# First full version of a hand-synchronised MetaFormer block: channel-norm attention over 256-pixel images, then a top-2 mixture-of-experts FFN, with shared PSUM banks and a pipelined expert loop

A Trainium2 kernel in raw Bass, reviewed for correctness before it was run.

## The reference

~~~python
import numpy as np
import jax
import jax.numpy as jnp
def _softmax(x, axis=-1):
    return jax.nn.softmax(x, axis=axis)
def _gelu(x):
    return jax.nn.gelu(x, approximate=True)
def _silu(x):
    return jax.nn.silu(x)
def _sigmoid(x):
    return jax.nn.sigmoid(x)
def _layernorm(x, axis=-1, eps=1e-05):
    m = jnp.mean(x, axis=axis, keepdims=True)
    v = jnp.var(x, axis=axis, keepdims=True)
    return (x - m) / jnp.sqrt(v + eps)
def _scatter_add(tgt, idx, src, axis=0):
    return tgt.at[idx].add(src)
def _segment_sum(src, seg, n):
    return jax.ops.segment_sum(src, seg, n)
kernel_name = 'mk_metaformer_d1_conv_nchw256_r4_3e5cf8'
def setup_inputs(seed: int=0):
    np.random.seed(seed)
    _w = jnp.asarray
    def _rec_inputs():
        import jax
        import jax.numpy as jnp
        _gk = jax.random.key(seed)
        x = -0.0002928 + 1 * jax.random.normal(jax.random.fold_in(_gk, 1), (4, 64, 16, 16), jnp.float32)
        return x
    x = _rec_inputs()
    def _L0_conv_setup():
        import jax, jax.numpy as jnp
        import numpy as np
        B, C, H, W = (4, 64, 16, 16)
        D = 16
        key = jax.random.key(seed)
        ks = jax.random.split(key, 7)
        s_in = 1.0 / np.sqrt(C)
        return {'x': jax.random.normal(ks[0], (B, C, H, W), dtype=jnp.float32), 'wq': jax.random.uniform(ks[1], (D, C), jnp.float32, -s_in, s_in), 'bq': jax.random.uniform(ks[2], (D,), jnp.float32, -s_in, s_in), 'wk': jax.random.uniform(ks[3], (D, C), jnp.float32, -s_in, s_in), 'bk': jax.random.uniform(ks[4], (D,), jnp.float32, -s_in, s_in), 'wv': jax.random.uniform(ks[5], (C, C), jnp.float32, -s_in, s_in), 'bv': jax.random.uniform(ks[6], (C,), jnp.float32, -s_in, s_in)}
    _L0_conv_all = _L0_conv_setup()
    _L0_conv_in = {k: v for k, v in _L0_conv_all.items() if k in ('wq', 'bq', 'wk', 'bk', 'wv', 'bv')}
    del _L0_conv_all
    def _L0_ffn_setup():
        import jax, jax.numpy as jnp
        import numpy as np
        TOP_K = 2
        LN_EPS = 1e-05
        key = jax.random.key(seed)
        ks = jax.random.split(key, 8)
        B, S, D, E, H = (16, 256, 64, 8, 256)
        x = jax.random.normal(ks[0], (B, S, D), dtype=jnp.float32)
        Wr = jax.random.normal(ks[1], (D, E), dtype=jnp.float32) * 0.1
        br = jnp.zeros((E,), dtype=jnp.float32)
        ln_g = jnp.ones((E, D), dtype=jnp.float32)
        ln_b = jnp.zeros((E, D), dtype=jnp.float32)
        W1 = jax.random.normal(ks[2], (E, D, H), dtype=jnp.float32) * (1.0 / np.sqrt(D))
        b1 = jnp.zeros((E, H), dtype=jnp.float32)
        W2 = jax.random.normal(ks[3], (E, H, D), dtype=jnp.float32) * (1.0 / np.sqrt(H))
        b2 = jnp.zeros((E, D), dtype=jnp.float32)
        return {'x': x, 'Wr': Wr, 'br': br, 'ln_g': ln_g, 'ln_b': ln_b, 'W1': W1, 'b1': b1, 'W2': W2, 'b2': b2}
    _L0_ffn_all = _L0_ffn_setup()
    _L0_ffn_in = {k: v for k, v in _L0_ffn_all.items() if k in ('Wr', 'br', 'ln_g', 'ln_b', 'W1', 'b1', 'W2', 'b2')}
    del _L0_ffn_all
    return {'x': x, 'L0_conv_wq': _L0_conv_in['wq'], 'L0_conv_bq': _L0_conv_in['bq'], 'L0_conv_wk': _L0_conv_in['wk'], 'L0_conv_bk': _L0_conv_in['bk'], 'L0_conv_wv': _L0_conv_in['wv'], 'L0_conv_bv': _L0_conv_in['bv'], 'L0_ffn_Wr': _L0_ffn_in['Wr'], 'L0_ffn_br': _L0_ffn_in['br'], 'L0_ffn_ln_g': _L0_ffn_in['ln_g'], 'L0_ffn_ln_b': _L0_ffn_in['ln_b'], 'L0_ffn_W1': _L0_ffn_in['W1'], 'L0_ffn_b1': _L0_ffn_in['b1'], 'L0_ffn_W2': _L0_ffn_in['W2'], 'L0_ffn_b2': _L0_ffn_in['b2']}
def reference(x, L0_conv_wq, L0_conv_bq, L0_conv_wk, L0_conv_bk, L0_conv_wv, L0_conv_bv, L0_ffn_Wr, L0_ffn_br, L0_ffn_ln_g, L0_ffn_ln_b, L0_ffn_W1, L0_ffn_b1, L0_ffn_W2, L0_ffn_b2):
    import jax
    import jax.numpy as jnp
    def _L0_conv_ref(x, wq, bq, wk, bk, wv, bv):
        import jax, jax.numpy as jnp
        import numpy as np
        B, C, H, W = (4, 64, 16, 16)
        D = 16
        b, c, h, w = x.shape
        xf = x.reshape(b, c, h * w)
        q = jnp.einsum('dc,bcn->bnd', wq, xf) + bq
        k = jnp.einsum('dc,bcn->bdn', wk, xf) + bk[:, None]
        v = jnp.einsum('oc,bcn->bon', wv, xf) + bv[:, None]
        attn = jax.nn.softmax(jnp.einsum('bnd,bdm->bnm', q, k), axis=-1)
        out = jnp.einsum('bcm,bnm->bcn', v, attn)
        return out.reshape(b, c, h, w)
    def _L0_ffn_ref(x, Wr, br, ln_g, ln_b, W1, b1, W2, b2):
        import jax, jax.numpy as jnp
        import numpy as np
        TOP_K = 2
        LN_EPS = 1e-05
        B, S, D = x.shape
        N = B * S
        xt = x.reshape(N, D)
        logits = xt @ Wr + br
        probs = jax.nn.softmax(logits, axis=-1)
        top_p, top_idx = jax.lax.top_k(probs, TOP_K)
        weights = top_p / top_p.sum(axis=-1, keepdims=True)
        mu = xt.mean(axis=-1, keepdims=True)
        var = ((xt - mu) ** 2).mean(axis=-1, keepdims=True)
        xn = (xt - mu) * jax.lax.rsqrt(var + LN_EPS)
        xe = xn[None, :, :] * ln_g[:, None, :] + ln_b[:, None, :]
        h = jax.nn.gelu(jnp.einsum('end,edh->enh', xe, W1) + b1[:, None, :], approximate=False)
        y = jnp.einsum('enh,ehd->end', h, W2) + b2[:, None, :]
        y_tok = jnp.transpose(y, (1, 0, 2))
        sel = jnp.take_along_axis(y_tok, top_idx[:, :, None], axis=1)
        out = (weights[:, :, None] * sel).sum(axis=1)
        return out.reshape(B, S, D)
    def _gn(v, G=32, eps=1e-05):
        B_, C_, H_, W_ = v.shape
        g = v.reshape(B_, G, C_ // G, H_, W_)
        m = jnp.mean(g, axis=(2, 3, 4), keepdims=True)
        s = jnp.var(g, axis=(2, 3, 4), keepdims=True)
        return ((g - m) / jnp.sqrt(s + eps)).reshape(v.shape)
    def _ln_c(v, eps=1e-06):
        m = jnp.mean(v, axis=1, keepdims=True)
        s = jnp.var(v, axis=1, keepdims=True)
        return (v - m) / jnp.sqrt(s + eps)
    def _ln_t(v, eps=1e-05):
        m = jnp.mean(v, axis=-1, keepdims=True)
        s = jnp.var(v, axis=-1, keepdims=True)
        return (v - m) / jnp.sqrt(s + eps)
    def _to_tokens(v):
        B_, C_, H_, W_ = v.shape
        return v.reshape(B_, C_, H_ * W_).transpose(0, 2, 1)
    def _from_tokens(t, like):
        B_, C_, H_, W_ = like.shape
        return t.transpose(0, 2, 1).reshape(B_, C_, H_, W_)
    x = x + _L0_conv_ref(_ln_c(x), L0_conv_wq, L0_conv_bq, L0_conv_wk, L0_conv_bk, L0_conv_wv, L0_conv_bv)
    t = _to_tokens(x)
    t = t + _L0_ffn_ref(_ln_t(t), L0_ffn_Wr, L0_ffn_br, L0_ffn_ln_g, L0_ffn_ln_b, L0_ffn_W1, L0_ffn_b1, L0_ffn_W2, L0_ffn_b2)
    x = _from_tokens(t, x)
    return x
_drawn_inputs = setup_inputs
def setup_inputs(seed=0):
    import zlib
    import numpy as np
    out = dict(_drawn_inputs(seed))
    spreads = {'L0_ffn_br': (0.0, 0.1),
     'L0_ffn_ln_g': (1.0, 0.2),
     'L0_ffn_ln_b': (0.0, 0.1),
     'L0_ffn_b1': (0.0, 0.1),
     'L0_ffn_b2': (0.0, 0.1)}
    factors = {}
    for name, (base, spread) in spreads.items():
        noise = np.random.default_rng([zlib.crc32(name.encode()), seed]).standard_normal(out[name].shape)
        drawn = base * np.exp(spread * noise) if base else spread * noise
        out[name] = jnp.asarray(drawn.astype(out[name].dtype))
    for name, factor in factors.items():
        out[name] = (out[name] * factor).astype(out[name].dtype)
    return out
~~~

## The kernel

A first version; none has passed the check yet.

The kernel computes the whole block on one core with explicit semaphores, treating the four images as two halves of 512 tokens so that the engines overlap. Attention folds the query and key projections into one augmented 65×65 matrix and gets the softmax row sum from a ones column in V. The FFN evaluates all eight experts densely. It uses fp16 high/low splits for near-fp32 matmuls and gates each expert's output with tanh-derived top-2 weights. The eight PSUM banks are reused from stage to stage, and the expert loop runs layer 2 a few units behind layer 1 through a four-slot ring.

~~~python
from contextlib import ExitStack
import concourse.bass as bass
from concourse import mybir
F32 = mybir.dt.float32
F16 = mybir.dt.float16
U32 = mybir.dt.uint32
ALU = mybir.AluOpType
ACT = mybir.ActivationFunctionType
AX_X = mybir.AxisListType.X
P = 128
IMAGES, C, PIX = 4, 64, 256
D = 16
E, HID = 8, 256
HALVES = 2
IMG = IMAGES // HALVES
TOK = IMG * PIX
TILES = TOK // P
PT = PIX // P
J = HID // P
UNITS = E * J
CA = C + 1
EPS_C, EPS_T = 1e-6, 1e-5
SX = 2.0 ** 8
SW = 2.0 ** 8
SG = 2.0 ** -8
RING = 4
FFN_LOADS = 9
LAG = 3
def cast_on_act(g):
    return g % 4 != 3
def sub_on_pool(g):
    return g % 2 == 1
def count(which, g):
    return sum(1 for i in range(g + 1) if which(i))
def build_block(nc, x, wq, bq, wk, bk, wv, bv, wr, br, ln_g, ln_b, w1, b1, w2, b2, out):
    with ExitStack() as ctx:
        def sb(name, shape, dt=F32):
            return ctx.enter_context(nc.sbuf_tensor(name, shape, dt))
        def sem(name):
            return ctx.enter_context(nc.semaphore(name))
        banks = ctx.enter_context(nc.psum_tensor("banks", [P, 8, 512], F32))
        BK = [[banks[:, 4 * h + i, :] for i in range(4)] for h in range(HALVES)]
        ps_xT = [BK[h][0][:, 0:TILES * C].rearrange("p (t c) -> p t c", t=TILES) for h in range(HALVES)]
        ps_xn = [BK[h][1] for h in range(HALVES)]
        ps_G = [BK[h][2] for h in range(HALVES)]
        ps_V = [BK[h][3][:, 0:TILES * C].rearrange("p (t c) -> p t c", t=TILES) for h in range(HALVES)]
        ps_S = [[BK[h][i].rearrange("p (t m) -> p t m", t=PT) for i in range(IMG)] for h in range(HALVES)]
        ps_PT = [[BK[h][2 + i] for i in range(IMG)] for h in range(HALVES)]
        ps_O = [BK[h][0].rearrange("p (t c) -> p t c", t=TILES) for h in range(HALVES)]
        ps_F = [BK[h][1] for h in range(HALVES)]
        ps_L = [BK[h][2][:, 0:TILES * E].rearrange("p (t e) -> p t e", t=TILES) for h in range(HALVES)]
        ps_wT = [BK[h][3] for h in range(HALVES)]
        ps_B2 = [BK[h][2][:, 0:TILES * C].rearrange("p (t c) -> p t c", t=TILES) for h in range(HALVES)]
        ps_z = [BK[0][0], BK[0][1]]
        ps_y = [BK[0][2 + i].rearrange("p (t c) -> p t c", t=TILES) for i in range(2)]
        ps_out = [BK[1][h] for h in range(HALVES)]
        ps_AT = BK[0][0][0:CA, 0:CA]
        ps_WvT = BK[0][1][0:CA, 0:C]
        ps_gb = BK[0][2][:, 0:2 * E]
        ps_b1 = BK[0][3][:, 0:2 * UNITS].rearrange("p (k j e) -> p k j e", k=2, j=J)
        X = sb("X", [C, IMAGES, PIX])
        WqA = sb("WqA", [D, CA])
        WkA = sb("WkA", [D, CA])
        WvA = sb("WvA", [C, CA])
        WrF = sb("WrF", [P, E])
        WrS = sb("WrS", [P, E], F16)
        brB = sb("brB", [P, E])
        GB = sb("GB", [2 * E, P])
        gT = sb("gT", [P, 2 * E])
        b1R = sb("b1R", [E, HID])
        b1C = sb("b1C", [P, 2, J, E])
        b1S = sb("b1S", [P, J, E])
        b2F = sb("b2F", [E, C])
        b2S = sb("b2S", [E, C])
        W1F = sb("W1F", [P, E, HID])
        W1G = sb("W1G", [P, E, HID])
        W1S = sb("W1S", [P, E, J, P], F16)
        W2F = sb("W2F", [P, E, J, C])
        W2S = sb("W2S", [P, E, J, 2, C], F16)
        ident = sb("ident", [P, P])
        iota = sb("iota", [P, E])
        half = sb("half", [P, 2 * TILES])
        AT = sb("AT", [CA, CA])
        WvT = sb("WvT", [CA, C])
        def both(name, shape, dt=F32):
            return [sb(f"{name}{h}", shape, dt) for h in range(HALVES)]
        xT = both("xT", [P, TILES, C])
        st = both("st", [P, TILES, 6])
        mv = both("mv", [P, TILES, 2])
        base1 = both("base1", [P, TILES])
        rs1 = both("rs1", [P, TILES])
        XnT = both("XnT", [P, TILES, CA])
        XN = both("XN", [CA, TOK])
        GS = both("GS", [CA, TOK])
        VT = both("VT", [P, TILES, CA])
        nmax = both("nmax", [P, TILES])
        PR = both("PR", [P, TILES, PIX])
        PTs = both("PTs", [P, IMG, PT, PIX])
        rsum = both("rsum", [P, TILES])
        T = both("T", [P, TILES, C])
        st2 = both("st2", [P, TILES, 6])
        mv2 = both("mv2", [P, TILES, 2])
        base2 = both("base2", [P, 2, TILES])
        rs2 = both("rs2", [P, 2, TILES])
        rs2s = both("rs2s", [P, TILES])
        X2 = both("X2", [P, TILES, 2, C])
        XH = both("XH", [P, TOK], F16)
        XL = both("XL", [P, TOK], F16)
        inv2 = both("inv2", [P, TILES])
        ratio = both("ratio", [P, TILES])
        LG = both("LG", [P, TILES, E])
        top = both("top", [P, TILES, 8])
        topi = both("topi", [P, TILES, 8], U32)
        topf = both("topf", [P, TILES, 2])
        gap = both("gap", [P, TILES])
        th = both("th", [P, TILES])
        wab = both("wab", [P, 2, TILES])
        hot = both("hot", [P, 2, TILES, E])
        gate = both("gate", [P, TILES, E])
        part = both("part", [P, 2, TILES, E])
        gateT = both("gateT", [E, TOK])
        acc = both("acc", [P, TILES, 2, C])
        fin = both("fin", [P, TILES, C])
        OUT = both("OUT", [C, TOK])
        H32 = sb("H32", [P, RING, TOK])
        HH = sb("HH", [P, RING, TOK], F16)
        HL = sb("HL", [P, RING, TOK], F16)
        x_in = [sem(f"x_in{h}") for h in range(HALVES)]
        qkv_in = sem("qkv_in")
        ffn_in = sem("ffn_in")
        w1_in = [sem(f"w1_in{e}") for e in range(E // 2)]
        w2_in = sem("w2_in")
        out_done = [sem(f"out_done{h}") for h in range(HALVES)]
        pool_step = sem("pool_step")
        consts_ready = sem("consts_ready")
        vec_step = sem("vec_step")
        AT_ps = sem("AT_ps")
        WvT_ps = sem("WvT_ps")
        AT_ready = sem("AT_ready")
        WvT_ready = sem("WvT_ready")
        gT_ps = sem("gT_ps")
        gT_ready = sem("gT_ready")
        b1_ps = sem("b1_ps")
        b1_ready = sem("b1_ready")
        b2_ready = sem("b2_ready")
        Wr_ready = sem("Wr_ready")
        W1_scaled = sem("W1_scaled")
        W1_hi = sem("W1_hi")
        W1_ready = sem("W1_ready")
        W2_hi = sem("W2_hi")
        W2_ready = sem("W2_ready")
        xT_ps = sem("xT_ps")
        var1_ready = sem("var1_ready")
        rs1_ready = sem("rs1_ready")
        xnT_ready = sem("xnT_ready")
        xT_copied = sem("xT_copied")
        xn_ps = sem("xn_ps")
        xn_ready = sem("xn_ready")
        G_ps = sem("G_ps")
        G_ready = sem("G_ready")
        V_ps = sem("V_ps")
        V_ready = sem("V_ready")
        S_ps = sem("S_ps")
        nmax_ready = sem("nmax_ready")
        prob_ready = sem("prob_ready")
        PT_ps = sem("PT_ps")
        PT_act = sem("PT_act")
        PT_dve = sem("PT_dve")
        O_ps = sem("O_ps")
        var2_ready = sem("var2_ready")
        rs2_ready = sem("rs2_ready")
        rs2b_ready = sem("rs2b_ready")
        x2_ready = sem("x2_ready")
        F_ps = sem("F_ps")
        XH_ready = sem("XH_ready")
        XL_ready = sem("XL_ready")
        L_ps = sem("L_ps")
        gap_ready = sem("gap_ready")
        th_ready = sem("th_ready")
        gate_ready = sem("gate_ready")
        wT_ps = sem("wT_ps")
        gateT_ready = sem("gateT_ready")
        B2_ps = sem("B2_ps")
        acc_ready = sem("acc_ready")
        z_ready = sem("z_ready")
        h32_ready = sem("h32_ready")
        hh_act = sem("hh_act")
        hh_dve = sem("hh_dve")
        hl_pool = sem("hl_pool")
        hl_dve = sem("hl_dve")
        layer2_done = sem("layer2_done")
        y_used = sem("y_used")
        fin_ready = sem("fin_ready")
        out_ps = sem("out_ps")
        out_ready = sem("out_ready")
        block = ctx.enter_context(nc.Block())
        def wait_hh(eng, g):
            if cast_on_act(g):
                eng.wait_ge(hh_act, count(cast_on_act, g))
            else:
                eng.wait_ge(hh_dve, g + 1 - count(cast_on_act, g))
        def wait_hl(eng, g):
            if sub_on_pool(g):
                eng.wait_ge(hl_pool, count(sub_on_pool, g))
            else:
                eng.wait_ge(hl_dve, g + 1 - count(sub_on_pool, g))
        @block.sync
        def _(sp):
            for h in range(HALVES):
                sp.dma_start(X[:, IMG * h:IMG * (h + 1), :],
                             x[IMG * h:IMG * (h + 1)].rearrange("b c y z -> c b (y z)")).then_inc(x_in[h], 16)
            sp.dma_start(WqA[:, 0:C], wq).then_inc(qkv_in, 16)
            sp.dma_start(WqA[:, C:CA], bq.rearrange("(d a) -> d a", a=1)).then_inc(qkv_in, 16)
            sp.dma_start(WkA[:, 0:C], wk).then_inc(qkv_in, 16)
            sp.dma_start(WkA[:, C:CA], bk.rearrange("(d a) -> d a", a=1)).then_inc(qkv_in, 16)
            sp.dma_start(WvA[:, 0:C], wv).then_inc(qkv_in, 16)
            sp.dma_start(WvA[:, C:CA], bv.rearrange("(d a) -> d a", a=1)).then_inc(qkv_in, 16)
            for k in range(2):
                sp.dma_start(GB[0:E, C * k:C * k + C], ln_g).then_inc(ffn_in, 16)
                sp.dma_start(GB[E:2 * E, C * k:C * k + C], ln_b).then_inc(ffn_in, 16)
                sp.dma_start(WrF[C * k:C * k + C, :], wr).then_inc(ffn_in, 16)
            sp.dma_start(b1R[:, :], b1).then_inc(ffn_in, 16)
            sp.dma_start(b2F[:, :], b2).then_inc(ffn_in, 16)
            sp.dma_start(brB[:, :], br.rearrange("(a e) -> a e", a=1).broadcast_to([P, E])).then_inc(ffn_in, 16)
            for q in range(E // 2):
                for k in range(2):
                    sp.dma_start(W1F[C * k:C * k + C, 2 * q:2 * q + 2, :],
                                 w1[2 * q:2 * q + 2].rearrange("e d h -> d e h")).then_inc(w1_in[q], 16)
                if q == 0:
                    sp.dma_start(W2F[:, :, :, :].rearrange("p e j d -> p e (j d)"),
                                 w2.rearrange("e (p j) d -> p e (j d)", j=J)).then_inc(w2_in, 16)
            for h in range(HALVES):
                sp.wait_ge(out_ready, h + 1)
                sp.dma_start(out[IMG * h:IMG * (h + 1)].rearrange("b c y z -> c b (y z)"),
                             OUT[h][:, :].rearrange("c (b n) -> c b n", b=IMG)).then_inc(out_done[h], 16)
            for h in range(HALVES):
                sp.wait_ge(out_done[h], 16)
        @block.gpsimd
        def _(pool):
            nc.gpsimd.memset(ident[:, :], 0.0).then_inc(pool_step, 1)
            pool.wait_ge(pool_step, 1)
            nc.gpsimd.affine_select(out=ident[:, :], in_=ident[:, :], compare_op=ALU.not_equal, fill=1.0,
                                    base=0, pattern=[[-1, P]], channel_multiplier=1)\
                .then_inc(consts_ready, 1)
            nc.gpsimd.memset(half[:, :], -0.5).then_inc(consts_ready, 1)
            for h in range(HALVES):
                last = nc.gpsimd.memset(XnT[h][:, :, C:CA], 1.0)
            last.then_inc(consts_ready, 1)
            for h in range(HALVES):
                nc.gpsimd.memset(VT[h][:, :, C:CA], 1.0)
                nc.gpsimd.memset(acc[h][:, :, 1, :], 0.0)
            for e in range(E):
                last = nc.gpsimd.memset(iota[:, e:e + 1], float(e))
            last.then_inc(consts_ready, 1)
            for h in range(HALVES):
                pool.wait_ge(var1_ready, h + 1)
                if h == 0:
                    pool.wait_ge(consts_ready, 2)
                nc.gpsimd.tensor_tensor(rs1[h][:, :], base1[h][:, :], half[:, 0:TILES], ALU.pow)\
                    .then_inc(rs1_ready, 1)
            def scale_w1(q):
                pool.wait_ge(w1_in[q], 32)
                if q == 0:
                    pool.wait_ge(gT_ready, 1)
                es = slice(2 * q, 2 * q + 2)
                nc.gpsimd.tensor_tensor(W1G[:, es, :], W1F[:, es, :],
                                        gT[:, es].unsqueeze(2).broadcast_to([P, 2, HID]),
                                        ALU.mult).then_inc(W1_scaled, 1)
            scale_w1(0)
            scale_w1(1)
            for h in range(HALVES):
                pool.wait_ge(var2_ready, h + 1)
                nc.gpsimd.tensor_tensor(rs2[h][:, 0, :], base2[h][:, 0, :], half[:, 0:TILES], ALU.pow)\
                    .then_inc(rs2_ready, 1)
                nc.gpsimd.tensor_tensor(rs2[h][:, 1, :], base2[h][:, 1, :], half[:, 0:TILES], ALU.pow)\
                    .then_inc(rs2b_ready, 1)
            scale_w1(2)
            scale_w1(3)
            for g in range(HALVES * UNITS):
                if sub_on_pool(g):
                    r = g % RING
                    pool.wait_ge(h32_ready, g + 1)
                    wait_hh(pool, g)
                    if g >= RING:
                        pool.wait_ge(layer2_done, g - RING + 1)
                    nc.gpsimd.tensor_tensor(HL[:, r, :], H32[:, r, :], HH[:, r, :], ALU.subtract)\
                        .then_inc(hl_pool, 1)
        @block.scalar
        def _(act):
            act.wait_ge(AT_ps, 1)
            nc.scalar.copy(AT[:, :], ps_AT).then_inc(AT_ready, 1)
            act.wait_ge(WvT_ps, 1)
            nc.scalar.copy(WvT[:, :], ps_WvT).then_inc(WvT_ready, 1)
            for h in range(HALVES):
                act.wait_ge(xn_ps, h + 1)
                nc.scalar.copy(XN[h][:, :], ps_xn[h][0:CA, :]).then_inc(xn_ready, 1)
                act.wait_ge(xnT_ready, h + 1)
                nc.scalar.copy(xT[h][:, :, :], ps_xT[h]).then_inc(xT_copied, 1)
            for h in range(HALVES):
                act.wait_ge(G_ps, h + 1)
                nc.scalar.copy(GS[h][:, :], ps_G[h][0:CA, :]).then_inc(G_ready, 1)
            for h in range(HALVES):
                for i in range(IMG):
                    act.wait_ge(nmax_ready, IMG * h + i + 1)
                    for t in range(PT):
                        k = PT * i + t
                        last = nc.scalar.activation(PR[h][:, k, :], ps_S[h][i][:, t, :], ACT.Exp,
                                                    bias=nmax[h][:, k:k + 1])
                    last.then_inc(prob_ready, 1)
            for h in range(HALVES):
                act.wait_ge(PT_ps, IMG * h + 1)
                nc.scalar.copy(PTs[h][:, 0, :, :], ps_PT[h][0].rearrange("p (t n) -> p t n", t=PT))\
                    .then_inc(PT_act, 1)
            def split_w1(q):
                act.wait_ge(W1_scaled, q + 1)
                for e in range(2 * q, 2 * q + 2):
                    last = nc.scalar.copy(W1S[:, e, :, :], W1G[:, e, :].rearrange("p (m j) -> p j m", j=J))
                last.then_inc(W1_hi, 1)
            split_w1(0)
            act.wait_ge(w2_in, 16)
            nc.scalar.mul(W2S[:, :, :, 0, :], W2F[:, :, :, :], SW).then_inc(W2_hi, 1)
            split_w1(1)
            for h in range(HALVES):
                act.wait_ge(F_ps, h + 1)
                nc.scalar.copy(XH[h][:, :], ps_F[h]).then_inc(XH_ready, 1)
            for h in range(HALVES):
                act.wait_ge(gap_ready, h + 1)
                nc.scalar.activation(th[h][:, :], gap[h][:, :], ACT.Tanh, scale=0.5).then_inc(th_ready, 1)
                act.wait_ge(wT_ps, h + 1)
                nc.scalar.copy(gateT[h][:, :], ps_wT[h][0:E, :]).then_inc(gateT_ready, 1)
            split_w1(2)
            split_w1(3)
            def output(h):
                act.wait_ge(out_ps, h + 1)
                nc.scalar.copy(OUT[h][:, :], ps_out[h][0:C, :]).then_inc(out_ready, 1)
            act.wait_ge(b1_ready, 1)
            for g in range(HALVES * UNITS):
                e, j = (g % UNITS) // J, g % J
                r = g % RING
                if g == UNITS + 8:
                    output(0)
                act.wait_ge(z_ready, g + 1)
                if g >= RING:
                    wait_hl(act, g - RING)
                    act.wait_ge(layer2_done, g - RING + 1)
                if cast_on_act(g):
                    nc.scalar.activation(HH[:, r, :], ps_z[g % 2], ACT.Gelu, bias=b1S[:, j, e:e + 1],
                                         scale=1.0 / (SX * SW)).then_inc(hh_act, 1)
                nc.scalar.activation(H32[:, r, :], ps_z[g % 2], ACT.Gelu, bias=b1S[:, j, e:e + 1],
                                     scale=1.0 / (SX * SW)).then_inc(h32_ready, 1)
            output(1)
        @block.vector
        def _(dve):
            chain = [0]
            def step(ins):
                chain[0] += 1
                ins.then_inc(vec_step, 1)
                dve.wait_ge(vec_step, chain[0])
            def stats(src, s6, m2):
                for t in range(TILES):
                    last = nc.vector.bn_stats(s6[:, t, :], src[:, t, :])
                step(last)
                for t in range(TILES):
                    last = nc.vector.bn_aggr(m2[:, t, :], s6[:, t, :])
                step(last)
            for h in range(HALVES):
                dve.wait_ge(xT_ps, h + 1)
                stats(ps_xT[h], st[h], mv[h])
                nc.vector.tensor_scalar(base1[h][:, :], mv[h][:, :, 1], EPS_C, None, ALU.add)\
                    .then_inc(var1_ready, 1)
            dve.wait_ge(gT_ps, 1)
            nc.vector.tensor_scalar(gT[:, 0:E], ps_gb[:, 0:E], SW, None, ALU.mult)
            nc.vector.tensor_copy(gT[:, E:2 * E], ps_gb[:, E:2 * E]).then_inc(gT_ready, 1)
            for h in range(HALVES):
                dve.wait_ge(rs1_ready, h + 1)
                if h == 0:
                    dve.wait_ge(consts_ready, 3)
                for t in range(TILES):
                    last = nc.vector.tensor_scalar(XnT[h][:, t, 0:C], ps_xT[h][:, t, :], mv[h][:, t, 0:1],
                                                   rs1[h][:, t:t + 1], ALU.subtract, ALU.mult)
                last.then_inc(xnT_ready, 1)
            dve.wait_ge(ffn_in, 16 * FFN_LOADS)
            step(nc.vector.tensor_scalar(WrS[:, :], WrF[:, :], SW, None, ALU.mult))
            nc.vector.scalar_tensor_tensor(out=WrS[C:P, :], in0=WrF[C:P, :], scalar=SW, in1=WrS[C:P, :],
                                           op0=ALU.mult, op1=ALU.subtract).then_inc(Wr_ready, 1)
            nc.vector.tensor_scalar(b2S[:, :], b2F[:, :], 1.0 / SG, None, ALU.mult).then_inc(b2_ready, 1)
            for h in range(HALVES):
                dve.wait_ge(V_ps, h + 1)
                if h == 0:
                    dve.wait_ge(consts_ready, 4)
                nc.vector.tensor_copy(VT[h][:, :, 0:C], ps_V[h]).then_inc(V_ready, 1)
            for h in range(HALVES):
                for i in range(IMG):
                    dve.wait_ge(S_ps, IMG * h + i + 1)
                    nc.vector.tensor_reduce(nmax[h][:, PT * i:PT * i + PT], ps_S[h][i], AX_X, ALU.max,
                                            negate=True).then_inc(nmax_ready, 1)
            for h in range(HALVES):
                dve.wait_ge(PT_ps, IMG * h + 2)
                nc.vector.tensor_copy(PTs[h][:, 1, :, :], ps_PT[h][1].rearrange("p (t n) -> p t n", t=PT))\
                    .then_inc(PT_dve, 1)
            def rest_w1(q):
                dve.wait_ge(W1_hi, q + 1)
                for e in range(2 * q, 2 * q + 2):
                    last = nc.vector.tensor_tensor(W1S[C:P, e, :, :],
                                                   W1G[C:P, e, :].rearrange("p (m j) -> p j m", j=J),
                                                   W1S[C:P, e, :, :], ALU.subtract)
                last.then_inc(W1_ready, 1)
            for h in range(HALVES):
                dve.wait_ge(O_ps, h + 1)
                step(nc.vector.reciprocal(rsum[h][:, :], ps_O[h][:, :, C]))
                dve.wait_ge(xT_copied, h + 1)
                for t in range(TILES):
                    last = nc.vector.scalar_tensor_tensor(out=T[h][:, t, :], in0=ps_O[h][:, t, 0:C],
                                                          scalar=rsum[h][:, t:t + 1], in1=xT[h][:, t, :],
                                                          op0=ALU.mult, op1=ALU.add)
                step(last)
                stats(T[h], st2[h], mv2[h])
                nc.vector.tensor_scalar(base2[h][:, 0, :], mv2[h][:, :, 1], 1.0 + EPS_T, EPS_T * EPS_T,
                                        ALU.mult, ALU.add)
                nc.vector.tensor_scalar(base2[h][:, 1, :], mv2[h][:, :, 1], EPS_T, None, ALU.add)\
                    .then_inc(var2_ready, 1)
            rest_w1(0)
            for h in range(HALVES):
                dve.wait_ge(rs2_ready, h + 1)
                step(nc.vector.tensor_scalar(rs2s[h][:, :], rs2[h][:, 0, :], SX, None, ALU.mult))
                for t in range(TILES):
                    last = nc.vector.tensor_scalar(X2[h][:, t, :, :],
                                                   T[h][:, t, :].unsqueeze(1).broadcast_to([P, 2, C]),
                                                   mv2[h][:, t, 0:1],
                                                   rs2s[h][:, t:t + 1], ALU.subtract, ALU.mult)
                last.then_inc(x2_ready, 1)
            dve.wait_ge(W2_hi, 1)
            nc.vector.scalar_tensor_tensor(out=W2S[:, :, :, 1, :].rearrange("p e j d -> p (e j) d"),
                                           in0=W2F[:, :, :, :].rearrange("p e j d -> p (e j) d"), scalar=SW,
                                           in1=W2S[:, :, :, 0, :].rearrange("p e j d -> p (e j) d"),
                                           op0=ALU.mult, op1=ALU.subtract).then_inc(W2_ready, 1)
            for h in range(HALVES):
                dve.wait_ge(XH_ready, h + 1)
                nc.vector.tensor_tensor(XL[h][:, :], ps_F[h], XH[h][:, :], ALU.subtract).then_inc(XL_ready, 1)
            rest_w1(1)
            dve.wait_ge(b1_ps, 1)
            step(nc.vector.tensor_copy(b1C[:, :, :, :], ps_b1))
            nc.vector.tensor_tensor(b1S[:, :, :], b1C[:, 0, :, :], b1C[:, 1, :, :], ALU.add).then_inc(b1_ready, 1)
            for h in range(HALVES):
                dve.wait_ge(rs2b_ready, h + 1)
                step(nc.vector.reciprocal(inv2[h][:, :], rs2s[h][:, :]))
                step(nc.vector.scalar_tensor_tensor(out=ratio[h][:, :], in0=rs2[h][:, 1, :], scalar=1.0 / SW,
                                                    in1=inv2[h][:, :], op0=ALU.mult, op1=ALU.mult))
                dve.wait_ge(L_ps, h + 1)
                for t in range(TILES):
                    last = nc.vector.scalar_tensor_tensor(out=LG[h][:, t, :], in0=ps_L[h][:, t, :],
                                                          scalar=ratio[h][:, t:t + 1], in1=brB[:, :],
                                                          op0=ALU.mult, op1=ALU.add)
                step(last)
                for t in range(TILES):
                    last = nc.vector.max(top[h][:, t, :], LG[h][:, t, :])
                step(last)
                nc.vector.tensor_tensor(gap[h][:, :], top[h][:, :, 0], top[h][:, :, 1], ALU.subtract)\
                    .then_inc(gap_ready, 1)
                for t in range(TILES):
                    last = nc.vector.max_index(topi[h][:, t, :], top[h][:, t, :], LG[h][:, t, :])
                step(last)
                step(nc.vector.tensor_copy(topf[h][:, :, :], topi[h][:, :, 0:2]))
                for k in range(2):
                    last = nc.vector.tensor_tensor(hot[h][:, k, :, :],
                                                   iota[:, :].unsqueeze(1).broadcast_to([P, TILES, E]),
                                                   topf[h][:, :, k:k + 1].broadcast_to([P, TILES, E]),
                                                   ALU.is_equal)
                dve.wait_ge(th_ready, h + 1)
                for k in range(2):
                    last = nc.vector.tensor_scalar(wab[h][:, k, :], th[h][:, :], (0.5 - k) * SG, 0.5 * SG,
                                                   ALU.mult, ALU.add)
                step(last)
                for k in range(2):
                    last = nc.vector.tensor_tensor(part[h][:, k, :, :], hot[h][:, k, :, :],
                                                   wab[h][:, k, :].unsqueeze(2).broadcast_to([P, TILES, E]),
                                                   ALU.mult)
                step(last)
                nc.vector.tensor_tensor(gate[h][:, :, :], part[h][:, 0, :, :], part[h][:, 1, :, :], ALU.add)\
                    .then_inc(gate_ready, 1)
            for h in range(HALVES):
                dve.wait_ge(B2_ps, h + 1)
                if h == 0:
                    dve.wait_ge(consts_ready, 4)
                nc.vector.tensor_tensor(acc[h][:, :, 0, :], T[h][:, :, :], ps_B2[h], ALU.add)\
                    .then_inc(acc_ready, 1)
            rest_w1(2)
            rest_w1(3)
            def gated_sum(s):
                h, e = s // E, s % E
                dve.wait_ge(layer2_done, J * (s + 1))
                if e > 0:
                    dve.wait_ge(y_used, s)
                else:
                    dve.wait_ge(acc_ready, h + 1)
                for t in range(TILES):
                    a = acc[h][:, t, :, :].rearrange("p k c -> p (k c)")
                    last = nc.vector.scalar_tensor_tensor(out=a, in0=ps_y[s % 2][:, t, :],
                                                          scalar=gate[h][:, t, e:e + 1], in1=a,
                                                          op0=ALU.mult, op1=ALU.add)
                last.then_inc(y_used, 1)
                if e == E - 1:
                    dve.wait_ge(y_used, s + 1)
                    nc.vector.tensor_tensor(fin[h][:, :, :], acc[h][:, :, 0, :], acc[h][:, :, 1, :], ALU.add)\
                        .then_inc(fin_ready, 1)
            for g in range(HALVES * UNITS):
                r = g % RING
                if not (cast_on_act(g) and sub_on_pool(g)):
                    dve.wait_ge(h32_ready, g + 1)
                if not cast_on_act(g):
                    nc.vector.tensor_copy(HH[:, r, :], H32[:, r, :]).then_inc(hh_dve, 1)
                if not sub_on_pool(g):
                    wait_hh(dve, g)
                    if g >= RING:
                        dve.wait_ge(layer2_done, g - RING + 1)
                    nc.vector.tensor_tensor(HL[:, r, :], H32[:, r, :], HH[:, r, :], ALU.subtract)\
                        .then_inc(hl_dve, 1)
                if g > LAG + 1 and (g - LAG) % J == J - 1:
                    gated_sum((g - LAG) // J - 1)
            gated_sum(HALVES * E - 2)
            gated_sum(HALVES * E - 1)
        @block.tensor
        def _(pe):
            pe.wait_ge(consts_ready, 1)
            for h in range(HALVES):
                pe.wait_ge(x_in[h], 16)
                for t in range(TILES):
                    last = nc.tensor.transpose(ps_xT[h][:, t, :], X[:, IMG * h + t // PT, P * (t % PT):P * (t % PT) + P],
                                               ident[0:C, 0:C])
                last.then_inc(xT_ps, 1)
            pe.wait_ge(qkv_in, 16 * 6)
            nc.tensor.matmul(ps_AT, WkA[:, :], WqA[:, :], start=True, stop=True).then_inc(AT_ps, 1)
            nc.tensor.transpose(ps_WvT, WvA[:, :], ident[0:C, 0:C]).then_inc(WvT_ps, 1)
            pe.wait_ge(ffn_in, 16 * FFN_LOADS)
            nc.tensor.transpose(ps_gb, GB[:, :], ident[0:2 * E, 0:2 * E]).then_inc(gT_ps, 1)
            for h in range(HALVES):
                pe.wait_ge(xnT_ready, h + 1)
                if h == 0:
                    pe.wait_ge(WvT_ready, 1)
                for t in range(TILES):
                    last = nc.tensor.transpose(ps_xn[h][0:CA, P * t:P * t + P], XnT[h][:, t, :], ident[:, :])
                last.then_inc(xn_ps, 1)
            pe.wait_ge(AT_ready, 1)
            pe.wait_ge(gT_ready, 1)
            for h in range(HALVES):
                pe.wait_ge(xn_ready, h + 1)
                nc.tensor.matmul(ps_G[h][0:CA, :], AT[:, :], XN[h][:, :], start=True, stop=True).then_inc(G_ps, 1)
                for t in range(TILES):
                    last = nc.tensor.matmul(ps_V[h][:, t, :], XN[h][:, P * t:P * t + P], WvT[:, :],
                                            start=True, stop=True)
                last.then_inc(V_ps, 1)
            for h in range(HALVES):
                pe.wait_ge(G_ready, h + 1)
                pe.wait_ge(xT_copied, h + 1)
                for i in range(IMG):
                    for t in range(PT):
                        k = PT * i + t
                        last = nc.tensor.matmul(ps_S[h][i][:, t, :], XN[h][:, P * k:P * k + P],
                                                GS[h][:, PIX * i:PIX * i + PIX], start=True, stop=True)
                    last.then_inc(S_ps, 1)
            for h in range(HALVES):
                pe.wait_ge(V_ready, h + 1)
                for i in range(IMG):
                    pe.wait_ge(prob_ready, IMG * h + i + 1)
                    for t in range(PT):
                        for m in range(PT):
                            c = PIX * m + P * t
                            last = nc.tensor.transpose(ps_PT[h][i][:, c:c + P], PR[h][:, PT * i + t, P * m:P * m + P],
                                                       ident[:, :])
                    last.then_inc(PT_ps, 1)
            for h in range(HALVES):
                for i in range(IMG):
                    if i == 0:
                        pe.wait_ge(PT_act, h + 1)
                    else:
                        pe.wait_ge(PT_dve, h + 1)
                    for t in range(PT):
                        for m in range(PT):
                            last = nc.tensor.matmul(ps_O[h][:, PT * i + t, 0:CA], PTs[h][:, i, m, P * t:P * t + P],
                                                    VT[h][:, PT * i + m, :], start=(m == 0), stop=(m == PT - 1))
                last.then_inc(O_ps, 1)
            for h in range(HALVES):
                pe.wait_ge(x2_ready, h + 1)
                for t in range(TILES):
                    last = nc.tensor.transpose(ps_F[h][:, P * t:P * t + P],
                                               X2[h][:, t, :, :].rearrange("p k c -> p (k c)"), ident[:, :])
                last.then_inc(F_ps, 1)
            for q in range(E // 2):
                pe.wait_ge(w1_in[q], 32)
            for e in range(E):
                for j in range(J):
                    nc.tensor.matmul(ps_b1[:, 0, j, e:e + 1], W1F[0:C, e, :].rearrange("p (m j) -> p j m", j=J)[:, j, :],
                                     gT[0:C, E + e:E + e + 1], start=True, stop=True)
            for j in range(J):
                last = nc.tensor.transpose(ps_b1[:, 1, j, :], b1R[:, :].rearrange("e (m j) -> e j m", j=J)[:, j, :],
                                           ident[0:E, 0:E])
            last.then_inc(b1_ps, 1)
            for h in range(HALVES):
                pe.wait_ge(XL_ready, h + 1)
                if h == 0:
                    pe.wait_ge(Wr_ready, 1)
                for t in range(TILES):
                    nc.tensor.matmul(ps_L[h][:, t, :], XH[h][:, P * t:P * t + P], WrS[:, :], start=True, stop=False)
                    last = nc.tensor.matmul(ps_L[h][:, t, :], XL[h][:, P * t:P * t + P], WrS[:, :],
                                            start=False, stop=True)
                last.then_inc(L_ps, 1)
            pe.wait_ge(b1_ready, 1)
            for h in range(HALVES):
                pe.wait_ge(gate_ready, h + 1)
                for t in range(TILES):
                    last = nc.tensor.transpose(ps_wT[h][0:E, P * t:P * t + P], gate[h][:, t, :], ident[:, :])
                last.then_inc(wT_ps, 1)
            pe.wait_ge(b2_ready, 1)
            for h in range(HALVES):
                pe.wait_ge(gateT_ready, h + 1)
                for t in range(TILES):
                    last = nc.tensor.matmul(ps_B2[h][:, t, :], gateT[h][:, P * t:P * t + P], b2S[:, :],
                                            start=True, stop=True)
                last.then_inc(B2_ps, 1)
            def layer1(g):
                h, e, j = g // UNITS, (g % UNITS) // J, g % J
                pe.wait_ge(W1_ready, e // 2 + 1)
                if g >= 2:
                    pe.wait_ge(h32_ready, g - 1)
                nc.tensor.matmul(ps_z[g % 2], W1S[:, e, j, :], XH[h][:, :], start=True, stop=False)
                nc.tensor.matmul(ps_z[g % 2], W1S[:, e, j, :], XL[h][:, :], start=False, stop=True)\
                    .then_inc(z_ready, 1)
            def layer2(g):
                e, j, s = (g % UNITS) // J, g % J, g // J
                if j == 0 and s >= 2:
                    pe.wait_ge(y_used, s - 1)
                wait_hh(pe, g)
                wait_hl(pe, g)
                for t in range(TILES):
                    hh = HH[:, g % RING, P * t:P * t + P]
                    hl = HL[:, g % RING, P * t:P * t + P]
                    nc.tensor.matmul(ps_y[s % 2][:, t, :], hh, W2S[:, e, j, :, :],
                                     start=(j == 0 and t == 0), stop=False, skip_group_check=True)
                    last = nc.tensor.matmul(ps_y[s % 2][:, t, 0:C], hl, W2S[:, e, j, 0, :],
                                            start=False, stop=(j == J - 1), skip_group_check=True)
                last.then_inc(layer2_done, 1)
            def final(h):
                pe.wait_ge(fin_ready, h + 1)
                for t in range(TILES):
                    last = nc.tensor.transpose(ps_out[h][0:C, P * t:P * t + P], fin[h][:, t, :], ident[:, :])
                last.then_inc(out_ps, 1)
            pe.wait_ge(W2_ready, 1)
            pe.wait_ge(acc_ready, HALVES)
            for g in range(HALVES * UNITS + LAG):
                if g < HALVES * UNITS:
                    layer1(g)
                if g >= LAG:
                    layer2(g - LAG)
                if g == UNITS + LAG + 4:
                    final(0)
            final(1)
_INS = ['x', 'L0_conv_wq', 'L0_conv_bq', 'L0_conv_wk', 'L0_conv_bk', 'L0_conv_wv', 'L0_conv_bv',
        'L0_ffn_Wr', 'L0_ffn_br', 'L0_ffn_ln_g', 'L0_ffn_ln_b', 'L0_ffn_W1', 'L0_ffn_b1', 'L0_ffn_W2',
        'L0_ffn_b2']
_OUTS = [((4, 64, 16, 16), 'float32')]
def kernel(**inputs):
    import numpy as _np
    import concourse.bacc as _bacc
    from concourse import mybir as _mybir
    from concourse.bass_utils import run_bass_kernel_spmd as _run
    nc = _bacc.Bacc("TRN2", target_bir_lowering=False, num_devices=1)
    arrays, args = {}, []
    for name in _INS:
        a = _np.ascontiguousarray(inputs[name])
        arrays[f"in_{name}_dram"] = a
        args.append(nc.dram_tensor(f"in_{name}_dram", a.shape, _mybir.dt.from_np(a.dtype), kind="ExternalInput").ap())
    for i, (shape, dtype) in enumerate(_OUTS):
        dt = _mybir.dt.from_np(_np.dtype(dtype))
        args.append(nc.dram_tensor(f"out_{i}_dram", shape, dt, kind="ExternalOutput").ap())
    build_block(nc, *args)
    r = _run(nc, [arrays], core_ids=[0])
    got = tuple(r.results[0][f"out_{i}_dram"] for i in range(len(_OUTS)))
    return got[0]
~~~

## The check

The check is the build for the chip, then a run in the instruction-level simulator with its race detector on. The run must end, and the outputs must be finite and agree with the reference within bounds. The ways it can end:

A. it passes
B. a data race: two accesses to the same memory (SBUF, PSUM or DRAM) that nothing orders, a PSUM bank conflict among them
C. a semaphore race: a wait that different increments can meet, or an increment or clear that is not ordered with a wait and can change what the wait sees
D. deadlock or hang: instructions wait on each other for ever, whether the build finds the cycle, the simulator stops, or the run times out
E. NaN or inf turns up in an output or on the way
F. wrong values: finite, but they differ from the reference by more than the check allows
G. a read of memory that was never written or still holds another tile's data, or an access out of bounds
H. the build refuses the kernel: no space, an operand or instruction that the hardware rules do not allow, or a check of the builder such as low-precision accumulation
I. the chip stops the program with an error

## The review, before the run

**PSUM bank 0, opening phase (least trusted).** `ps_xT[0]` is `BK[0][0][:, 0:TILES * C]`, which is bank 0, columns 0–255. `ps_AT = BK[0][0][0:CA, 0:CA]` is bank 0, partitions 0–64, columns 0–64. The two overlap byte for byte: all of tile 0's channels, and channel 0 of tile 1.

- PE transposes into `ps_xT`, raises `xT_ps`, then waits only for `pe.wait_ge(qkv_in, 16 * 6)` before `nc.tensor.matmul(ps_AT, ...)`.
- DVE waits for `xT_ps` and runs `stats(ps_xT[h], st[h], mv[h])` on the same bank. No semaphore from DVE reaches PE before the `ps_AT` write, so the `bn_stats` reads and that write are unordered.
- By the Trainium skill's PSUM page, the chip does not arbitrate two engines on one bank and quadrant. Even disjoint columns would collide.
- `ps_xT[0]` stays live afterwards. DVE reads it for `XnT[0]`, and ACT copies it to `xT[0]` as the residual. DVE passes `gT_ps` first, and PE raises that after the `ps_AT` matmul, so both reads find the 65×65 product in place of x. Without a detector the values would still be wrong.

The other early aliases are guarded. `ps_WvT` against `ps_xn[0]` has `WvT_ready`, and `ps_gb` against `ps_G[0]` has `gT_ready`. `AT_ready` only protects the later consumer of AT.

**Count of `gated_sum` calls.** There are 16 slots, s = 0…15. The loop calls it when `g > LAG + 1 and (g - LAG) % J == J - 1`. With LAG = 3 and J = 2 that means g = 6, 8, …, 30, giving s = 0…12. The tail calls s = 14 and s = 15, so s = 13 is never run.

`gated_sum(14)` waits `y_used >= 14` while the count stands at 13. PE's `layer2(30)` also waits `y_used >= 14`. This is a certain hang near the end, but it comes long after the bank 0 conflict. With LAG = 2 the count would be right.

**Other bank reuse, found ordered.**
- S over xT and xn: `xT_copied` and `G_ready`.
- PT over G and V: `G_ready` and `V_ready`.
- O over S: `prob_ready`, which follows `nmax_ready`.
- b1 over PT: `PT_dve`. wT over b1: `b1_ready`.
- B2 over L: through `gate_ready`.
- z and y over earlier tenants: `acc_ready` at 2.

**Expert ring, found ordered.** `H32[r]` is rewritten after `wait_hl(act, g - RING)`. `HH` and `HL` are rewritten after `layer2_done >= g - 3`; the DVE cast inherits this through `h32_ready`. `ps_z` reuse waits `h32_ready >= g - 1`, and H32 is ACT's last read of z. `ps_y` reuse waits `y_used >= s - 1`.

**Semaphore totals.** `qkv_in` is 6×16, `ffn_in` is 9×16, and each `w1_in` is 2×16, all waited at the full total. Each compute semaphore has one incrementing engine. `consts_ready` reaches 4, all from Pool in order.

**Same-engine hazards.** DVE chains use `step`. The in-place low-half writes to `WrS` follow a step, and those to `W1S` follow `W1_hi`. Pool waits `pool_step` before `affine_select`.

**Written bits.** Layer 2 sets `start` only at j = 0, t = 0. That clears the whole bank, and later tiles overwrite where bits are clear, as the PSUM page allows. O's groups run one after another.

**Numerics and layout.** The double LayerNorm folds to v(1+ε)+ε², which is right. SX, SW and SG cancel. Hidden index m·2+j is consistent across W1, b1 and W2. fp16 ranges are safe.

**Build.** SBUF use is roughly 105 KiB per partition. Small doubts remain over Pool `pow` and the three-dimensional `W2S` moving operand.

The conflict on bank 0 arises within the first few instructions of PE and DVE. The hang can come first only if the detector reports after the run ends.

Chances: A 1%, B 69%, C 2%, D 19%, E 1%, F 3%, G 1%, H 4%, I 0%.

Forecast: B

## The result

The version failed with a data race.

~~~text
PsumBankConflict: PSUM bank conflict (core 0): PE WRITE(banks) and the earlier DVE READ(banks) both use PSUM bank 0, partitions 0-31, and nothing orders them: the earlier instruction is DVE instruction #4 and engine PE is only synchronized with DVE instructions through #0. Two engines may not access one 2048-byte PSUM bank within the same 32-partition quadrant at the same time, reads included and whether or not their bytes overlap (here partitions 0-127 on DVE and 0-64 on PE): the bank is one single-ported RAM per partition and the hardware does not arbitrate. On trn2 the NEFF runs to completion and NRT reports TRAINIUM_NC_ERROR_TYPE_PSUM_COLLISION (NRT_EXEC_COMPLETED_WITH_ERR, code 1004), a colliding read can return corrupted data and a colliding Activation or DVE write is mostly dropped; measured for every pairing of a PE write, an Activation read or write and a DVE read or write in one block, clean across quadrants and across banks. Order the two with a semaphore wait, or put them on different banks. (neuron-cc's scheduler fences such pairs, in a pass concourse does not run; Tile serializes the accesses to each PSUM bank.)
Prior Instruction I-403 : DVE BNStats out=[dt.float32@st0_set+18:[[24, 128], [1, 6]]] in=[dt.float32@banks_set+192:[[4096, 128], [1, 64]]]  update:S[vec_step]++1
Current Instruction I-796 :  PE Matmult wait:S[qkv_in]>=96 out=[dt.float32@banks_set:[[4096, 65], [1, 65]]] in=[dt.float32@WqA_set:[[65, 16], [1, 65]], dt.float32@WkA_set:[[65, 16], [1, 65]]] start_tensor_calc=True stop_tensor_calc=True tile_size=(32, 128) tile_position=(0, 0)  update:S[AT_ps]++1
~~~

## The repair

A later version passed the same check. Against the failing version:

~~~diff
--- before.py
+++ after.py
@@ -54,10 +54,10 @@
         ps_z = [BK[0][0], BK[0][1]]
         ps_y = [BK[0][2 + i].rearrange("p (t c) -> p t c", t=TILES) for i in range(2)]
         ps_out = [BK[1][h] for h in range(HALVES)]
-        ps_AT = BK[0][0][0:CA, 0:CA]
-        ps_WvT = BK[0][1][0:CA, 0:C]
-        ps_gb = BK[0][2][:, 0:2 * E]
-        ps_b1 = BK[0][3][:, 0:2 * UNITS].rearrange("p (k j e) -> p k j e", k=2, j=J)
+        ps_AT = BK[0][2][0:CA, 0:CA]
+        ps_WvT = BK[0][3][0:CA, 0:C]
+        ps_gb = BK[1][3][:, 0:2 * E]
+        ps_b1 = BK[1][3][:, 0:2 * UNITS].rearrange("p (k j e) -> p k j e", k=2, j=J)
         X = sb("X", [C, IMAGES, PIX])
         WqA = sb("WqA", [D, CA])
         WkA = sb("WkA", [D, CA])
@@ -517,8 +517,8 @@
                         .then_inc(hl_dve, 1)
                 if g > LAG + 1 and (g - LAG) % J == J - 1:
                     gated_sum((g - LAG) // J - 1)
-            gated_sum(HALVES * E - 2)
-            gated_sum(HALVES * E - 1)
+            for s in range((HALVES * UNITS - LAG) // J - 1, HALVES * E):
+                gated_sum(s)
         @block.tensor
         def _(pe):
             pe.wait_ge(consts_ready, 1)
@@ -535,12 +535,11 @@
             nc.tensor.transpose(ps_gb, GB[:, :], ident[0:2 * E, 0:2 * E]).then_inc(gT_ps, 1)
             for h in range(HALVES):
                 pe.wait_ge(xnT_ready, h + 1)
-                if h == 0:
-                    pe.wait_ge(WvT_ready, 1)
                 for t in range(TILES):
                     last = nc.tensor.transpose(ps_xn[h][0:CA, P * t:P * t + P], XnT[h][:, t, :], ident[:, :])
                 last.then_inc(xn_ps, 1)
             pe.wait_ge(AT_ready, 1)
+            pe.wait_ge(WvT_ready, 1)
             pe.wait_ge(gT_ready, 1)
             for h in range(HALVES):
                 pe.wait_ge(xn_ready, h + 1)
~~~

## Which parts matter

Each of these was run through the same check:

- the repair without its part at lines 538 to 539 (from `if h == 0:`) of the failing version: passed the check
- the repair without its part at lines 544 to 544 (from `pe.wait_ge(gT_ready, 1)`) of the failing version: passed the check
- only the part of the repair at lines 57 to 60 (from `ps_AT = BK[0][0][0:CA, 0:CA]`) of the failing version: deadlocked ("DeadlockException: Deadlock detected! / simulate(): machine quiescent with 10 timeline(s) still parked — deadlock: /   core 0 I-1400: parked on SemWait { wait: SyncWait { sync_type: semaphore, id: 169, ant_name: Some("y_used"), wait_mode: sem_ge_imm, wait_value: Some(14), wait_reg: None }, receive_overhead_ns: 12 }")
- the repair without its part at lines 520 to 521 (from `gated_sum(HALVES * E - 2)`) of the failing version: deadlocked ("DeadlockException: Deadlock detected! / simulate(): machine quiescent with 10 timeline(s) still parked — deadlock: /   core 0 I-1400: parked on SemWait { wait: SyncWait { sync_type: semaphore, id: 169, ant_name: Some("y_used"), wait_mode: sem_ge_imm, wait_value: Some(14), wait_reg: None }, receive_overhead_ns: 12 }")
- only the part of the repair at lines 520 to 521 (from `gated_sum(HALVES * E - 2)`) of the failing version: failed with a data race, as before
- only the part of the repair at lines 538 to 539 (from `if h == 0:`) of the failing version: failed with a data race, as before

## Why

**The race.** Two names cover PSUM bank 0 during the opening phase. `ps_xT[0]` is `BK[0][0][:, 0:TILES * C]`, which is columns 0 to 255 on 128 partitions. The failing version also places `ps_AT = BK[0][0][0:CA, 0:CA]` there, on partitions 0 to 64, columns 0 to 64.

PE transposes x into `ps_xT[0]` and `ps_xT[1]` and raises `xT_ps` after each half. It then waits only for `pe.wait_ge(qkv_in, 16 * 6)`, a DMA semaphore, and issues `nc.tensor.matmul(ps_AT, ...)`. DVE, released by `xT_ps`, runs `stats(ps_xT[h], st[h], mv[h])` on the same bank. Nothing DVE does reaches PE before that matmul, which is the message's "only synchronized with DVE instructions through #0".

The printed pair fits. The `BNStats` reads at `banks_set+192`, which is 3·64, and writes at `st0_set+18`, which is 3·6. It is therefore the t = 3 `bn_stats` of half 0, the fourth DVE instruction and the one carrying `vec_step`. The current instruction waits `S[qkv_in]>=96` and updates `S[AT_ps]`. Columns 192 to 255 and 0 to 64 share no byte. The rule is per bank and 32-partition quadrant.

**Why a wait alone would be the wrong cure.** `ps_xT[0]` is still needed after the statistics. DVE passes `dve.wait_ge(gT_ps, 1)` before it builds `XnT[0]`, and PE raises `gT_ps` only after the `ps_AT` matmul. ACT's copy to `xT[0]` waits for `xnT_ready`, later still. On partitions 0 to 64 both would read the product in columns 0 to 64. Making PE wait for `xT_copied` before the `ps_AT` matmul would close a cycle in the present order (not run).

**What removes it.** The part at lines 57 to 60 moves `ps_AT` to bank 2 and `ps_WvT` to bank 3, and moves `ps_gb` and `ps_b1` to `BK[1][3]`. Run alone, it draws no race report and goes on to a deadlock. This is a cure, because the live x tile is no longer overwritten.

The new neighbours are ordered:
- `AT_ready` precedes the write of `ps_G[0]`.
- `gT_ready` precedes `ps_V[1]`.
- `PT_dve` at 2 precedes `ps_b1`, and `b1_ready` precedes `ps_wT[1]`.

`ps_gb` could not stay in bank 2 beside `ps_AT`, since PE writes it with no wait on ACT's copy of `ps_AT` (not run).

**A second, separate fault.** In the expert loop `gated_sum` is called at g = 6, 8, …, 30, giving s = 0 to 12. The tail calls s = 14 and 15, so 13 is skipped and `y_used` stops at 13. DVE then reaches `gated_sum(14)`, whose wait for `y_used` at 14 precedes its own increment in DVE order. PE's `layer2(30)` also waits for 14. The deadlock message shows that value; it does not say which of the two I-1400 is.

The loop from `(HALVES * UNITS - LAG) // J - 1` = 13 restores the missing call. Without it the repair deadlocks, and alone it leaves the race. It has nothing to do with the reported conflict, but passing needs it.

**Lines that are not needed.** The two `WvT_ready` edits can each be left out. Without the added wait, `xn_ready` still orders PE behind ACT's `WvT` copy, which ACT issues before its `XN` copies. The deletion only drops a wait whose bank reason has gone.

**Not settled.** The four lines of the bank part were not run one by one. By reading, `ps_WvT` in bank 1 and `ps_b1` in bank 3 were already ordered.

## On a chip

It would do harm on a chip: the Trainium skill's PSUM page says that two engines on one bank and quadrant are not arbitrated, that the run ends with error 1004, and that colliding reads return wrong data. Whether the `bn_stats` reads overlap the matmul in time depends on when the weight loads land. By the order in the code, the later reads for `XnT[0]` and `xT[0]` would find part of x overwritten whatever the timing (not run). By the same reading this version would not reach its end at all, since the skipped `gated_sum(13)` leaves DVE and PE waiting for `y_used` at 14 (not run on a chip).

## The review in hindsight

The forecast was right, in letter and in cause. The deciding step was to set the two slices of bank 0 side by side and then ask which semaphore runs from DVE to PE: "No semaphore from DVE reaches PE before the `ps_AT` write". The tool names that same matmul and a `bn_stats` from that same call.

The review also noted that "Even disjoint columns would collide", which is what the reported pair turned out to be. It went past the first race to the reads that come after `gT_ps`, which shows why a wait on the statistics alone would not have saved the values.

Counting the `gated_sum` calls by number found the skipped s = 13, and two runs of repair parts confirm the wait for 14. Ranking that hang behind the bank conflict was correct, since it lies near the end of the expert loop. Its small doubts about the build did not come true in the repaired version, which keeps those operations.

## What to carry to other kernels

When several names are carved from one PSUM bank, list each tenant's last reader, and check that the next writer waits for that reader on every engine, not merely for its own inputs. Judge by bank and 32-partition quadrant rather than by columns, as the Trainium skill's PSUM page says. If the old data is still needed after the new write, move the tenant instead of adding a wait, and check the neighbours in its new bank the same way. In a loop with a lag and a hand-written tail, list the indices of both and check that together they cover every one, because a skipped increment can park the waits that count on it.
